# A change to a kernel

A Trainium2 kernel in raw Bass. Each change is traced through the code before it is run; then its result is given, and at the end why.

## The inputs

From the reference program:

~~~python
kernel_name = 'mk_conv_attn_hybrid_d2_conv_nchw128_r2_bd0cf8'
~~~

The reference program's inputs, by name, type and shape:

~~~text
x: float32 [16, 64, 56, 56]
L0_conv_w2: float32 [64, 64, 1, 3]
L0_conv_p6w: float32 [1, 64, 7, 1]
L0_conv_w7: float32 [64, 1, 1, 5]
L0_conv_w8: float32 [64, 1, 5, 5]
L0_conv_p9w: float32 [1, 1, 7, 64]
L1_attn_mask: bool [4, 2048]
L1_attn_wq_w: float32 [1024, 64]
L1_attn_wq_b: float32 [1024]
L1_attn_wk_w: float32 [1024, 64]
L1_attn_wk_b: float32 [1024]
L1_attn_wv_w: float32 [1024, 64]
L1_attn_wv_b: float32 [1024]
L1_attn_dense_w: float32 [64, 1024]
L1_attn_dense_b: float32 [64]
L1_ffn_gate_w: float32 [32, 64]
L1_ffn_gate_b: float32 [32]
L1_ffn_weight1: float32 [32, 65, 256]
L1_ffn_weight2: float32 [32, 257, 64]
~~~

## The kernel

This version passes the check below. Parts that the changes do not touch are left out, as marked.

~~~python
import math
import concourse.bass as bass
from concourse import mybir
from contextlib import ExitStack
F32, F16, BF16 = mybir.dt.float32, mybir.dt.float16, mybir.dt.bfloat16
ALU = mybir.AluOpType
ACT = mybir.ActivationFunctionType
AX = mybir.AxisListType
P = 128
IMAGES, C, H, W = 16, 64, 56, 56
S = H * W
PAIRS = IMAGES // 2
HEADS = 16
FEAT = HEADS * C
NCHUNK = FEAT // P
ROWS = 8
PIX = ROWS * W
NPIX = S // PIX
TILES = (S + P - 1) // P
LAST = S - (TILES - 1) * P
GROUP = 2 * PIX // P
GROUPS = [(g, min(GROUP, TILES - g)) for g in range(0, TILES, GROUP)]
NG = len(GROUPS)
SUB = PIX // 2
COLGROUP = 8
STEPS = 2 * NPIX
EXPERTS, HIDDEN = 32, 256
PADH, PITCH = H + 8, W + 6
GSIZE = 4 + PADH * PITCH + 8
PADH2, PADW2 = H + 6, W + 4
SPLIT = PITCH // 2
COLS = SPLIT + 6
HALFP = 2 * H
COLGROUPS = [(g, min(COLGROUP, COLS - g)) for g in range(0, COLS, COLGROUP)]
STRIP = 32
TURN = STRIP // 2
# ... lines 37 to 43 stand in the diff
SCALE_TILES = [None, None, 9, 10]
SPLIT_TILES = [None, None, 11, 12]
UTS_TILES = [None, 2, 13, 15]
DIAGONALS = 8
HALVES = (slice(0, C), slice(C, P))
CORR_SCALE = -1.0 / math.sqrt(S * 7 * C)
# ... lines 50 to 62 stand in the diff
CONV_PARTS += [((H - ROWS, H - ROWS // 2), ROWS // 2)]
def slot_of_step(j, lag):
    return j >= lag and (j - lag) % 4 == 0 and (j - lag) // 4 < STEPS
def tile_rows(t):
    return LAST if t == TILES - 1 else P
class Signal:
    def __init__(self, sem, per_pair, setup=0, unit=1):
        self.sem, self.per, self.setup, self.unit = sem, per_pair, setup, unit
    def first(self, n):
        return self.sem, n * self.unit
    def at(self, pair, n):
        return self.sem, pair * (self.per * self.unit) + (self.setup + n) * self.unit
    def after(self, n):
        return self.sem, (self.setup + PAIRS * self.per + n) * self.unit
def program(nc, x, w2, p6w, w7, w8, p9w, wq_w, wq_b, wk_w, wk_b, wv_w, wv_b, dense_w, dense_b,
# ... lines 78 to 80 left out
    with ctx:
# ... lines 82 to 84 left out
        def signal(name, per_pair=0, setup=0, unit=1):
            return Signal(ctx.enter_context(nc.semaphore(name)), per_pair, setup, unit)
        arena = sb("arena", [P, S + GSIZE + PADH2 * PADW2])
        X = arena[:, 0:S]
        G = arena[:, S:S + GSIZE]
        def g_window(row, col, rows):
            at = 4 + row * PITCH + col
            return G[:, at:at + rows * PITCH].rearrange("p (h w) -> p h w", w=PITCH)[:, :, 0:W]
        T2 = arena[:, S + GSIZE:].rearrange("p (h w) -> p h w", w=PADW2)
        QSIZE = NCHUNK * PIX
        region = sb("region", [P, COLS * P + 2 * S])
        Q = [region[:, i * QSIZE:(i + 1) * QSIZE].rearrange("p (c n) -> p c n", n=PIX) for i in range(3)]
        UCOL = region[:, 0:COLS * P].rearrange("p (j c) -> p j c", c=P)
        un1 = region[:, 0:TILES * P]
        E = region[:, QSIZE:QSIZE + 2 * FEAT].rearrange("p (b f) -> p b f", b=2)
# ... lines 100 to 104 left out
        Y = sb("Y", [P, S])
# ... lines 106 to 113 left out
        U2 = plane[:, :]
        small = sb("small", [P, S])
        MW = [small[:, i * FEAT:(1 + i) * FEAT].rearrange("p (c o) -> p c o", o=P) for i in range(2)]
        KK = [small[:, 2 * FEAT + i * NCHUNK * STRIP:2 * FEAT + (i + 1) * NCHUNK * STRIP]
# ... lines 118 to 123 stand in the diff
        D7 = sb("D7", [P, C])
        W2T = sb("W2T", [P, 3, P])
        P9T = sb("P9T", [P, 7, C])
        L10 = sb("L10", [P, 7, C])
# ... lines 128 to 137 left out
        DS = sb("DS", [P, PIX])
        OS = sb("OS", [P, 2, PIX])
# ... lines 140 to 143 left out
        W8C = sb("W8C", [P, 25])
# ... lines 145 to 149 left out
        BS = sb("BS", [P, NPIX, 6])
# ... lines 151 to 159 left out
        def front_uses(first=0):
            return [(("t2", n), misc()) for n in range(first, NPIX)]
        def back_uses(routing):
            uses = [(("ucol", g), misc()) for g in range(len(COLGROUPS))]
            uses += [("t3", "D")]
            uses += [(("wt", g), misc()) for g in range(2)] if routing else []
            uses += [("t3t", misc())] + ([("pool", "E")] if routing else [])
            for g in range(NG):
                uses += [(("conv", g), misc())]
                uses += [(("yt", g - 1), misc())] if g in (1, 2) else []
                uses += [(("uts", i, 0), misc()) for i in range(2)] if g == 2 else []
            return uses
        def pair_uses(last):
            uses = []
            for k in range(KTILES):
                uses += [(("kp", k), "AB"[k % 2])]
                uses += [(("yt", YT_TILES.index(k)), "C")] if k in YT_TILES else []
                uses += [(("kv", 0, 0), "C")] if k == 2 else []
                if k in UTS_TILES:
                    uses += [(("uts", i, UTS_TILES.index(k)), "DE"[i]) for i in range(2)]
                uses += [("gmean", "D")] if k == MEAN_TILE and not last else []
                uses += [("gvar", "E")] if k == VAR_TILE and not last else []
                uses += [(("kv", 1, 0), "D"), (("kv", 1, 1), "E")] if k == TILES else []
# ... lines 183 to 194 stand in the diff
            return uses + ([(("wt", g), misc()) for g in range(2)] + [("pool", "D")] if last
                           else back_uses(True))
        final_uses = [("hid", "A")] + [(("eo", g), "BC"[g % 2]) for g in range(2)]
        final_uses += [(("add", q, n), "ABC"[(q * NPIX + n) % 3]) for q in range(PAIRS) for n in range(NPIX)]
        spans = {
            "setup": [(k, misc()) for k in ("wk", "wq", "wd", "vd", "w2", "gw")]
            + [("gmean", misc()), ("gvar", misc())] + front_uses() + back_uses(False),
            "loop": pair_uses(False), "last": pair_uses(True), "final": final_uses}
        order, base = {}, {}
        count = dict.fromkeys("ABCDE", 0)
        for span, uses in spans.items():
            base[span] = dict(count)
            for key, a in uses:
                count[a] += 1
                order[span, key] = (a, count[a] - base[span][a])
            if span == "loop":
                per_pair = {a: count[a] - base[span][a] for a in "ABCDE"}
                count = {a: base[span][a] + (PAIRS - 1) * per_pair[a] for a in "ABCDE"}
# ... lines 213 to 215 left out
        class Here:
            def __init__(self, span, pair=0):
                self.span, self.pair = span, pair
            def value(self, a, n):
                if self.span == "loop":
                    return self.pair * per_pair[a] + (base["loop"][a] + n)
                return base[self.span][a] + n
            def area(self, key):
                return ps[order[self.span, key][0]]
            def room(self, key):
                a, n = order[self.span, key]
                return emptied_s[a].sem, self.value(a, n - 1 + spare[a])
            def filled(self, key):
                a, n = order[self.span, key]
                return filled_s[a].sem, self.value(a, n)
            def emptied(self, key):
                a, n = order[self.span, key]
                return emptied_s[a].sem, self.value(a, n + spare[a])
            def all_emptied(self, keys):
                return list({order[self.span, k][0]: self.emptied(k) for k in keys}.values())
            def all_before(self, which="ABC"):
                return [(emptied_s[a].sem, self.value(a, spare[a])) for a in which]
            def fill(self, key):
                return filled_s[order[self.span, key][0]].sem, 1
            def empty(self, key):
                return emptied_s[order[self.span, key][0]].sem, 1
# ... lines 242 to 245 left out
        def passed(eng):
            eng.sem_inc(waits_passed.sem, 1)
        loaded = signal("loaded", setup=1, unit=16 * 26)
        zeroed = signal("zeroed", setup=1)
        vstep = signal("vstep", per_pair=VLOOP, setup=VSETUP)
        prepared = signal("prepared", setup=4)
        x_loaded = signal("x_loaded", 1, unit=16)
# ... lines 253 to 258 stand in the diff
        ln2_sums = signal("ln2_sums", NG)
        ln2_std = signal("ln2_std", NG)
        un1_ready = signal("un1_ready", NG)
        un2_ready = signal("un2_ready", NG)
        u_high = signal("u_high", NG)
        u_split = signal("u_split", NG)
# ... lines 265 to 267 left out
        q_used = signal("q_used", 3 * STEPS)
        eq_ready = signal("eq_ready", 4 * STEPS)
        recip_ready = signal("recip_ready", STEPS)
        gstep = signal("gstep", 3 * STEPS)
        split_ready = signal("split_ready", STEPS)
# ... lines 273 to 277 left out
        w_stored = signal("w_stored", 1, setup=1, unit=16)
# ... lines 279 to 320 left out
        def _(sp):
# ... lines 322 to 338 left out
            sp.dma_start(X, x_v[0:P, :]).then_inc(x_loaded.sem, 16)
            sp.wait_ge(*zeroed.first(1))
# ... lines 341 to 344 left out
            def pair_of_images(here):
# ... lines 346 to 349 left out
                if here.span == "loop":
                    sp.dma_start(X, x_v[bass.ds((pair + 1) * P, P), :]).then_inc(x_loaded.sem, 16)
                else:
                    sp.dma_start(W1S, weight1.rearrange("e d h -> d e h")).then_inc(w1_loaded.sem, 16)
                sp.wait_ge(*here.emptied(("fold", NPIX - 1)))
# ... lines 355 to 362 left out
            end = Here("final")
            def last_load(k):
# ... lines 365 to 367 left out
                if k == BACK:
                    sp.wait_ge(*end.emptied("hid"))
# ... lines 370 to 378 left out
            sp.wait_ge(*Here("last").emptied("pool"))
# ... lines 380 to 391 left out
            for first, half in ((0, C), (2, 0), (4, C), (6, 0)):
                for i in range(2):
                    at, qs = half + i * EXPERTS, slice(first, first + 2)
                    sp.dma_start(OD[at:at + EXPERTS, qs, i * C:(i + 1) * C],
                                 o_v[i][:, qs]).then_inc(od_loaded.sem, 16)
            for k in range(PAIRS):
                b, n = last_buffer(k)
                q = LAST_ORDER[k]
                for w in end.all_emptied([("add", k, n) for n in range(NPIX)]):
                    sp.wait_ge(*w)
                sp.dma_start(out_v[q * P:(q + 1) * P, :], LT[b]).then_inc(last_out[b].sem, 16)
                if 2 <= k < PAIRS - BACK + 1:
                    last, turns = last_buffer(k - 1)
                    sp.wait_ge(*last_out[last].after(turns))
# ... lines 406 to 409 left out
        def _(pool):
# ... lines 411 to 422 left out
            pool.wait_ge(*loaded.first(1))
            def pair_of_images(here):
                pair = here.pair
                for k in range(KTILES):
                    i, t = divmod(k, TILES)
# ... lines 428 to 430 left out
                        pool.wait_ge(*products_done(k - 3, here))
                    r = tile_rows(t)
                    pool.tensor_tensor(
                        out=UA[0:r, k % 3], op=ALU.mult,
# ... lines 435 to 441 stand in the diff
                    passed(pool)
                    parts = RS3[:, s % 2]
                    pool.tensor_copy(parts, RR[:, 1]).then_inc(gstep.sem, 1)
                    pool.wait_ge(*gstep.at(pair, 3 * s + 1))
                    pool.tensor_tensor(out=RR[:, 2], in0=RR[:, 1], in1=parts,
                                       op=ALU.subtract).then_inc(gstep.sem, 1)
                    pool.wait_ge(*gstep.at(pair, 3 * s + 2))
                    passed(pool)
                    pool.tensor_copy(parts[32:64], RR[32:64, 2])
                    pool.tensor_copy(parts[64:96], RR[64:96, 2]).then_inc(gstep.sem, 1)
# ... lines 452 to 457 stand in the diff
            pool.wait_ge(*Here("last").emptied("pool"))
            pool.memset(OD, 0.0).then_inc(od_zeroed.sem, 1)
        @block.scalar
        def _(act):
            act.wait_ge(*zeroed.first(1))
            act.wait_ge(*loaded.first(1))
# ... lines 464 to 467 left out
            def front(here, chunks):
                for n in chunks:
                    key = ("t2", n)
                    act.wait_ge(*here.filled(key))
                    act.activation(T2[:, 3 + n * ROWS:3 + (n + 1) * ROWS, 2:2 + W],
                                   here.area(key)[:, 0:PIX].rearrange("p (h w) -> p h w", w=W),
                                   ACT.Copy).then_inc(*here.empty(key))
            def tokens(here, which, g):
                key, (t, m) = ({1: "yt", 2: "yt2"}[which], g), GROUPS[g]
                act.wait_ge(*here.filled(key))
                src = here.area(key)[:, 0:m * P].rearrange("p (t c) -> p t c", c=P)
                full = m if g < NG - 1 else m - 1
                ins = act.activation(UT[which][:, t:t + full, :], src[:, 0:full], ACT.Copy)
                if full < m:
                    ins = act.activation(UT[which][0:LAST, t + full, :], src[0:LAST, full], ACT.Copy)
                ins.then_inc(*here.empty(key))
            def deviations(sums, std, pair, g):
                act.wait_ge(*sums.at(pair, g + 1))
                act.activation(ST[:, g % 2, 2, :], ST[:, g % 2, 1, :], ACT.Sqrt, scale=1.0 / C,
                               bias=EPS[:, 0:1])\
                    .then_inc(std.sem, 1)
            def high_part(pair, g):
                t, m = GROUPS[g]
                act.wait_ge(*un1_ready.at(pair, g + 1))
                act.activation(UHL[:, 2 * t:2 * t + 2 * m, 0, :], UN[1][:, 2 * t:2 * t + 2 * m, :], ACT.Copy)\
                    .then_inc(u_high.sem, 1)
            def split_tokens(here, g):
                for i in range(2):
# ... lines 496 to 498 left out
                    act.activation(UTS[i][:, t * P:t * P + n], here.area(key)[:, 0:512].bitcast(F16)[:, 0:n],
                                   ACT.Copy).then_inc(*here.empty(key))
            def routing_weights(here):
                for g in range(2):
# ... lines 503 to 506 left out
                    ins = act.activation(WT[:, 16 * g:16 * g + full, :], src[:, 0:full], ACT.Copy)
                    if full < m:
                        ins = act.activation(WT[0:LAST, 16 * g + full, :], src[0:LAST, full], ACT.Copy)
                    ins.then_inc(*here.empty(key))
            def back(here, pair, routing):
                for g, (j, m) in enumerate(COLGROUPS):
                    key = ("ucol", g)
                    act.wait_ge(*here.filled(key))
                    act.activation(UCOL[0:HALFP, j:j + m, :],
                                   here.area(key)[0:HALFP, 0:m * P].rearrange("p (j c) -> p j c", c=P),
                                   ACT.Copy).then_inc(*here.empty(key))
# ... lines 518 to 524 left out
                    deviations(ln1_sums, ln1_std, pair, g)
                    high_part(pair, g)
            def shares(here):
                act.wait_ge(*lmax_ready.at(here.pair, 1))
                act.activation(EW, LG, ACT.Exp, bias=MX[:, 8:9], accum_out=MX[:, 9:10])\
# ... lines 530 to 535 stand in the diff
                    wide = FEAT // (1 + i)
                    act.wait_ge(*here.filled(key))
                    act.activation(AT[i][:, b * wide:(b + 1) * wide], here.area(key)[:, 0:wide], ACT.Copy)\
                        .then_inc(*here.empty(key))
            def pair_of_images(here):
                pair = here.pair
                for k in range(KTILES):
                    r = tile_rows(k % TILES)
                    act.wait_ge(*here.filled(("kp", k)))
                    act.activation(E[0:r, k % 2], here.area(("kp", k))[0:r, :], ACT.Exp,
# ... lines 546 to 555 left out
                    if k == VAR_TILE and here.span == "loop":
# ... lines 557 to 559 left out
                products_out(here, 1)
                for j in range(ALL_SLOTS):
                    if j < SLOTS:
                        key = ("qp", *divmod(j, 4))
                        act.wait_ge(*here.filled(key))
# ... lines 565 to 570 stand in the diff
                        deviations(ln2_sums, ln2_std, pair, LN2_SLOTS[j - 5])
                    if here.span == "loop" and j in FRONT_SLOTS:
                        front(here, [FRONT_SLOTS[j]])
                deviations(ln2_sums, ln2_std, pair, NG - 1)
                for g, (t, m) in enumerate(GROUPS):
                    key, n = ("u2", g), min(S - t * P, m * P)
                    act.wait_ge(*here.filled(key))
                    act.activation(U2[:, t * P:t * P + n], here.area(key)[:, 0:n], ACT.Copy)\
                        .then_inc(*here.empty(key))
                for n in range(NPIX):
                    key = ("lg", n)
                    act.wait_ge(*here.filled(key))
                    act.activation(LG[:, n * PIX:(n + 1) * PIX], here.area(key)[0:C, 0:PIX], ACT.Identity,
                                   bias=GBC[:, 0:1]).then_inc(*here.empty(key))
                if here.span == "loop":
# ... lines 586 to 589 left out
            start = Here("setup")
            act.wait_ge(*zeroed.first(2))
            group_norm(start)
            front(start, range(NPIX))
            back(start, 0, False)
            with act.Fori(0, PAIRS - 1) as pair:
                pair_of_images(Here("loop", pair))
            pair_of_images(Here("last", PAIRS - 1))
            end = Here("final")
            act.wait_ge(*end.filled("hid"))
            act.activation(HID, end.area("hid")[:, :].rearrange("p (a e b) -> p a e b", a=2, b=IMAGES),
                           ACT.Gelu).then_inc(*end.empty("hid"))
        @block.vector
        def _(dve):
            links = [0]
            now = [vstep.first]
# ... lines 606 to 611 left out
            dve.wait_ge(*zeroed.first(1))
            dve.wait_ge(*loaded.first(1))
# ... lines 614 to 633 left out
            for m in range(3):
                rows = slice(32 * m, 32 * m + 32)
                for j in range(2):
# ... lines 637 to 639 left out
                    link(dve.tensor_tensor(out=SEL[:, j, m, j, :].rearrange("p (g c h) -> p g c h", g=2, h=2),
                                           in0=rows_of_heads[:, 0, 0:2], in1=rows_of_heads[:, 1, 0:2],
                                           op=ALU.add))
            turns = IDN[:, :].rearrange("p (j a r) -> p j a r", a=2, r=TURN)
            link(dve.tensor_tensor(out=FOLD[:, :].rearrange("p (j r) -> p j r", r=TURN),
                                   in0=turns[:, :, 0], in1=turns[:, :, 1], op=ALU.add))
            link(dve.tensor_copy(BD[:, :, P], IDN[:, C - 1:C].broadcast_to([P, HEADS])))
            link(dve.tensor_copy(BD[:, :, P + 1], IDN[:, P - 1:P].broadcast_to([P, HEADS])))
            start = Here("setup")
# ... lines 649 to 669 left out
            dve.wait_ge(*zeroed.first(2))
            def group_norm(pair, n):
                if n == 0:
                    dve.wait_ge(*x_loaded.at(pair, 1))
                dve.bn_stats(out=BS[:, n, :], in_=X[:, n * PIX:(n + 1) * PIX]).then_inc(stats.sem, 1)
                if n == NPIX - 1:
                    dve.wait_ge(*stats.at(pair, NPIX))
                    passed(dve)
                    dve.bn_aggr(out=MV[:, 0:2], in_=BS[:, :, :]).then_inc(gn_mean.sem, 1)
            def group_norm_variance(here):
# ... lines 680 to 683 left out
                dve.tensor_tensor(out=MV[:, 5:6], in0=MV[:, 4:5], in1=MV[:, 1:2], op=ALU.add)\
                    .then_inc(*here.empty("gmean"))
            def group_norm_apply(here):
                dve.wait_ge(*here.emptied("gvar"))
                link(dve.reciprocal(MV[:, 7:8], MV[:, 6:7]))
# ... lines 689 to 707 stand in the diff
                        window, w = T2[:, row + 3:row + rows + 3, k:k + W], W7C
                        if k == 0:
                            for at in here.all_emptied([("t2", n) for n in range(2 * g, min(2 * g + 2, NPIX))]):
                                dve.wait_ge(*at)
                    chunk = X[:, row * W:(row + rows) * W].rearrange("p (h w) -> p h w", w=W)
                    dve.scalar_tensor_tensor(out=chunk, in0=window, scalar=w[:, k:k + 1], in1=chunk,
                                             op0=ALU.mult, op1=ALU.add).then_inc(taps_done.sem, 1)
                piece[0] = end
            def taps(here):
# ... lines 717 to 724 left out
                dve.tensor_tensor(out=L10[:, 3, :], in0=L10[:, 3, :], in1=D7[:, :], op=ALU.add)\
# ... lines 726 to 733 left out
            def conv_residual(here, pair, g):
                key, (parts, rows) = ("conv", g), CONV_PARTS[g]
                dve.wait_ge(*here.filled(key))
                if g == 0:
                    dve.wait_ge(*(taps_done.first(FIRST_PIECES) if here.span == "setup"
                                  else taps_done.at(pair, PIECES)))
                for b, row in enumerate(parts):
                    cut = slice(row * W, (row + rows) * W)
                    for i in range(2):
                        ins = dve.tensor_tensor(
                            out=Y[HALVES[i], cut], in0=here.area(key)[HALVES[i ^ b], i * 512:i * 512 + rows * W],
                            in1=X[HALVES[i], cut], op=ALU.add)
                ins.then_inc(*here.empty(key))
            def norm_part(here, which, sums, g, part):
                t, m = GROUPS[g]
                u = UN[which][:, 2 * t:2 * t + 2 * m, :]
                st = ST[:, g % 2, :, 0:2 * m]
                if part == 0:
                    dve.wait_ge(*here.emptied(({1: "yt", 2: "yt2"}[which], g)))
                    link(dve.tensor_reduce(out=st[:, 0], in_=u, axis=AX.X, op=ALU.add))
                    link(dve.tensor_scalar(st[:, 3], st[:, 0], 1.0 / C, None, ALU.mult))
                elif part == 1:
                    link(dve.tensor_tensor(out=u, in0=u, in1=st[:, 3].unsqueeze(2).broadcast_to([P, 2 * m, C]),
                                           op=ALU.subtract))
                elif part == 2:
                    link(dve.tensor_tensor(out=SQ[:, 0:2 * m, :], in0=u, in1=u, op=ALU.mult))
                else:
                    dve.tensor_reduce(out=st[:, 1], in_=SQ[:, 0:2 * m, :], axis=AX.X, op=ALU.add)\
                        .then_inc(sums.sem, 1)
            def norm_sums(here, which, sums, g):
                for part in range(4):
                    norm_part(here, which, sums, g, part)
            def norm_scale(which, std, pair, g):
                t, m = GROUPS[g]
                u = UN[which][:, 2 * t:2 * t + 2 * m, :]
# ... lines 769 to 780 left out
                dve.tensor_tensor(out=UHL[:, 2 * t:2 * t + 2 * m, 1, :], op=ALU.subtract,
                                  in0=UN[1][:, 2 * t:2 * t + 2 * m, :],
                                  in1=UHL[:, 2 * t:2 * t + 2 * m, 0, :]).then_inc(u_split.sem, 1)
            def routing(here):
# ... lines 785 to 790 stand in the diff
                    .then_inc(l2_ready.sem, 1)
            def shares(here):
                dve.wait_ge(*exp_ready.at(here.pair, 2))
                link(dve.tensor_tensor(out=EW, in0=EW, in1=L2, op=ALU.subtract))
# ... lines 795 to 803 left out
            def back(here, pair, before):
                if before is not None:
                    routing(here)
                    depthwise(here, pair, 7)
                    shares(here)
                if before is not None:
                    depthwise(here, pair, PIECES)
                else:
                    depthwise(here, pair, 51)
                taps(here)
                if before is None:
                    depthwise(here, pair, PIECES)
# ... lines 816 to 818 left out
                for g in range(NG):
# ... lines 820 to 824 left out
            def k_features(here, k):
# ... lines 826 to 831 left out
                dve.scalar_tensor_tensor(out=KT[0:r, k % 3], in0=E[0:r, k % 2], scalar=1.0,
# ... lines 833 to 846 left out
            def q_features(here, s, cc):
                n, key = 4 * s + cc, ("qp", s, cc)
                dve.wait_ge(*eq_ready.at(here.pair, n + 1))
                if s >= 3:
                    dve.wait_ge(*(here.filled(("out", s - 3)) if cc == 3
                                  else q_used.at(here.pair, 3 * (s - 3) + cc + 1)))
                dve.scalar_tensor_tensor(
                    out=Q[s % 3][:, 2 * cc:2 * cc + 2, :], in0=EQ[:, cc % 2], scalar=1.0,
                    in1=here.area(key)[:, :].rearrange("p (c n) -> p c n", c=2)[:, :, 0:PIX],
                    op0=ALU.min, op1=ALU.max).then_inc(*here.empty(key))
            def q_scale(here, s, cc):
                key = ("rb", s, cc)
                q = Q[s % 3][:, 2 * cc:2 * cc + 2, :]
                dve.wait_ge(*here.filled(key))
                dve.tensor_tensor(out=q, in0=q, op=ALU.mult,
                                  in1=here.area(key)[:, :].rearrange("p (c n) -> p c n", c=2)[:, :, 0:PIX])\
                    .then_inc(*here.empty(key))
            def den_parts(here, s):
                n = s // 2
                dve.wait_ge(*here.filled(("den", s)))
                dve.tensor_tensor(out=DS[:, :], in0=here.area(("den", s))[:, 0:PIX],
                                  in1=CST[:, n * PIX:(n + 1) * PIX], op=ALU.mult)\
                    .then_inc(*here.empty(("den", s)))
            def den_guard(here, s):
                dve.wait_ge(*here.filled(("dsum", s)))
                dve.tensor_scalar(RR[:, 0], here.area(("dsum", s))[0:96, 0:SUB], DEN_EPS, None, ALU.add)\
                    .then_inc(*here.empty(("dsum", s)))
            def den_reciprocal(here, s):
                dve.wait_ge(*here.emptied(("dsum", s)))
                if s >= 1:
                    dve.wait_ge(*split_ready.at(here.pair, s))
                dve.reciprocal(RR[:, 1], RR[:, 0]).then_inc(recip_ready.sem, 1)
            def out_parts(here, s):
                n = s // 2
                dve.wait_ge(*here.filled(("out", s)))
                dve.tensor_tensor(out=OS[:, s % 2], in0=here.area(("out", s))[:, 0:PIX],
                                  in1=CST[:, n * PIX:(n + 1) * PIX], op=ALU.mult)\
                    .then_inc(*here.empty(("out", s)))
            def out_residual(here, n):
                cut = slice(n * PIX, (n + 1) * PIX)
                dve.wait_ge(*here.filled(("fold", n)))
                dve.scalar_tensor_tensor(out=Y[:, cut], in0=here.area(("fold", n))[:, 0:PIX],
                                         scalar=DBC[:, 0:1], in1=Y[:, cut], op0=ALU.add, op1=ALU.add)\
                    .then_inc(*here.empty(("fold", n)))
            def pair_of_images(here):
                pair = here.pair
                conv = here.span == "loop"
                for k in range(KTILES):
# ... lines 895 to 902 left out
                    if conv and STATS_TILE <= k < STATS_TILE + NPIX:
# ... lines 904 to 906 left out
                    if conv and k == NORM_TILE:
                        group_norm_apply(here)
                    if conv and k > NORM_TILE:
                        depthwise(here, pair + 1, K_PIECES)
# ... lines 911 to 936 stand in the diff
                    depthwise(here, pair + 1, FRONT_PIECES)
                if here.span == "loop":
                    back(here, pair + 1, pair)
                else:
# ... lines 941 to 943 left out
            for n in range(NPIX):
# ... lines 945 to 949 left out
            with dve.Fori(0, PAIRS - 1) as pair:
                links[0] = piece[0] = 0
                now[0] = lambda n: vstep.at(pair, n)
                pair_of_images(Here("loop", pair))
# ... lines 954 to 956 left out
            pair_of_images(Here("last", PAIRS - 1))
            end = Here("final")
            dve.memset(ONES, 1.0).then_inc(ones_ready.sem, 1)
            for g in range(2):
                dve.wait_ge(*end.filled(("eo", g)))
                dve.tensor_copy(EO[:, 16 * g:16 * g + 16, :],
                                end.area(("eo", g))[0:IMAGES, :].rearrange("p (e o) -> p e o", o=C))\
                    .then_inc(*end.empty(("eo", g)))
            for k in range(PAIRS):
# ... lines 966 to 968 left out
                for n in range(NPIX):
                    key, cut = ("add", k, n), slice(n * PIX, (n + 1) * PIX)
                    dve.wait_ge(*end.filled(key))
                    dve.tensor_tensor(out=LT[b][:, cut], in0=end.area(key)[:, 0:PIX], in1=LT[b][:, cut],
                                      op=ALU.add).then_inc(*end.empty(key))
        @block.tensor
        def _(pe):
            pe.wait_ge(*zeroed.first(1))
            pe.wait_ge(*loaded.first(1))
            start = Here("setup")
            for m, (n, w) in enumerate((("wk", "k"), ("wq", "q"))):
                pe.wait_ge(*prepared.first(m + 1))
# ... lines 981 to 987 left out
            pe.wait_ge(*prepared.first(4))
            pe.wait_ge(*start.emptied("wd"))
# ... lines 990 to 1004 left out
            pe.wait_ge(*start.emptied("gw"))
            def group_norm(here, pair, key):
                pe.wait_ge(*(gn_mean.at(pair, 1) if key == "gmean" else here.emptied("gmean")))
# ... lines 1008 to 1011 left out
            def front(here, pair, chunks):
                for n in chunks:
                    if n == 0:
                        pe.wait_ge(*g_ready.at(pair, 1))
                    key = ("t2", n)
                    pe.wait_ge(*here.room(key))
                    for k in range(3):
                        ins = pe.matmul(here.area(key)[:, 0:PIX], W2T[:, k, :],
                                        g_window(4 + n * ROWS, k - 1, ROWS), start=k == 0, stop=k == 2)
# ... lines 1021 to 1038 left out
            def turned_correlations(here):
                pe.wait_ge(*here.emptied("t3"))
                pe.wait_ge(*here.room("t3t"))
                passed(pe)
# ... lines 1043 to 1047 left out
            def conv(here, g):
                key, (parts, rows) = ("conv", g), CONV_PARTS[g]
                pe.wait_ge(*here.room(key))
                passed(pe)
                first = here.span == "setup"
                def quarters(weights, window, start, stop):
                    for b, row in enumerate(parts):
                        for i in range(2):
                            ins = pe.matmul(here.area(key)[HALVES[i ^ b], i * 512:i * 512 + rows * W],
                                            weights[HALVES[i]], window(row)[HALVES[i]], start=start, stop=stop)
                    return ins
                for j in range(DIAGONALS if first else 0):
                    k = 25 - DIAGONALS + j
                    quarters(DIAG[:, j, :], lambda row: g_window(row + 2 * (k // 5), 2 * (k % 5) - 4, rows),
                             j == 0, False)
                if g == 0:
                    pe.wait_ge(*here.emptied("t3t"))
                    for w in here.all_emptied([("t2", m) for m in range(NPIX)]):
                        pe.wait_ge(*w)
                    passed(pe)
                for k in range(7):
                    ins = quarters(L10[:, k, :], lambda row: T2[:, row + k:row + k + rows, 2:2 + W],
                                   k == 0 and not first, k == 6)
                ins.then_inc(*here.fill(key))
            def to_tokens(here, which, g):
                key, (t, m) = ({1: "yt", 2: "yt2"}[which], g), GROUPS[g]
                pe.wait_ge(*here.room(key))
                passed(pe)
# ... lines 1076 to 1079 left out
            def split_tokens(here, pair, g):
                pe.wait_ge(*u_split.at(pair, g + 1))
                for i in range(2):
                    key, (t, m) = ("uts", i, g), GROUPS[g]
                    pe.wait_ge(*here.room(key))
                    passed(pe)
# ... lines 1086 to 1091 left out
            def routing_weights(here):
                pe.wait_ge(*w_ready.at(here.pair, 1))
                for g in range(2):
                    key = ("wt", g)
                    pe.wait_ge(*here.room(key))
                    passed(pe)
# ... lines 1098 to 1127 left out
            def k_project(here, k):
# ... lines 1129 to 1134 left out
                for n in range(2):
                    cut = slice(n * 512, (n + 1) * 512)
# ... lines 1137 to 1140 left out
            def k_products(here, k):
# ... lines 1142 to 1146 left out
                pe.wait_ge(*here.emptied(("kp", k)))
# ... lines 1148 to 1158 left out
            def head_matrices(here, i):
                for b in range(1 + i):
                    pe.wait_ge(*here.emptied(("kv", i, b)))
# ... lines 1162 to 1180 left out
            def q_denominators(here, s, g):
                key, i = ("den", s), s % 2
                if g == 0:
                    pe.wait_ge(*here.room(key))
                    if s < 2:
                        for w in here.all_emptied([("m", i, 0), ("m", i, 1)]):
                            pe.wait_ge(*w)
                        passed(pe)
                for w in here.all_emptied([("qp", s, 2 * g), ("qp", s, 2 * g + 1)]):
                    pe.wait_ge(*w)
                for j in range(STRIPS):
                    c = STRIPS * g + j
                    ins = pe.matmul(here.area(key)[j * STRIP:(j + 1) * STRIP, 0:PIX], KK[i][:, c, :],
                                    Q[s % 3][:, c, :], start=g == 0, stop=g == 1)
                if g == 1:
                    ins.then_inc(*here.fill(key))
            def q_sums(here, s):
                key = ("dsum", s)
                pe.wait_ge(*here.emptied(("den", s)))
# ... lines 1200 to 1205 left out
            def q_broadcast(here, s, cc):
                key = ("rb", s, cc)
                pe.wait_ge(*split_ready.at(here.pair, s + 1))
                pe.wait_ge(*here.room(key))
                for a in range(2):
                    c = 2 * cc + a
                    for j in range(2):
                        at = a * 512 + j * SUB
                        ins = pe.matmul(here.area(key)[:, at:at + SUB],
                                        SELB[:, j, 2 * c:2 * c + 2, :].rearrange("p h c -> p (h c)"),
                                        RS3[:, s % 2], start=True, stop=True)
                ins.then_inc(*here.fill(key))
            def q_output(here, s, cc):
# ... lines 1219 to 1221 left out
                pe.wait_ge(*here.emptied(("rb", s, cc)))
                for c in (2 * cc, 2 * cc + 1):
                    ins = pe.matmul(here.area(key)[:, 0:PIX], MW[i][:, c, :], Q[s % 3][:, c, :],
# ... lines 1225 to 1229 left out
            def q_fold(here, n):
                key = ("fold", n)
                pe.wait_ge(*here.emptied(("out", 2 * n + 1)))
                pe.wait_ge(*here.room(key))
                for i in range(2):
                    ins = pe.matmul(here.area(key)[i * C:(i + 1) * C, 0:PIX], FOLD[:, :], OS[:, i],
                                    start=True, stop=True)
                ins.then_inc(*here.fill(key))
            def pair_of_images(here):
# ... lines 1239 to 1241 left out
                for k in range(KTILES + 2):
# ... lines 1243 to 1250 left out
                    if here.span == "loop" and k == MEAN_TILE:
                        group_norm(here, pair + 1, "gmean")
                    if here.span == "loop" and k == VAR_TILE:
                        group_norm(here, pair + 1, "gvar")
# ... lines 1255 to 1281 stand in the diff
                    pe.wait_ge(*here.room(key))
                    passed(pe)
                    for a in range(m):
                        r = tile_rows(t + a)
# ... lines 1286 to 1288 left out
                for w in here.all_emptied([("u2", g) for g in range(NG)]):
                    pe.wait_ge(*w)
                for n in range(NPIX):
                    key = ("lg", n)
                    pe.wait_ge(*here.room(key))
                    pe.matmul(here.area(key)[0:C, 0:PIX], GWT[:, :], U2[:, n * PIX:(n + 1) * PIX],
                              start=True, stop=True).then_inc(*here.fill(key))
                if here.span == "loop":
# ... lines 1297 to 1302 left out
            front(start, 0, range(NPIX))
            back(start, 0, False)
            with pe.Fori(0, PAIRS - 1) as pair:
                pair_of_images(Here("loop", pair))
            pair_of_images(Here("last", PAIRS - 1))
            end = Here("final")
            pe.wait_ge(*w1_loaded.after(1))
            pe.wait_ge(*end.room("hid"))
            pe.wait_ge(*Here("last").emptied("pool"))
            for e in range(EXPERTS):
                for a in range(2):
                    col = (a * EXPERTS + e) * IMAGES
                    ins = pe.matmul(end.area("hid")[:, col:col + IMAGES], W1S[:, e, a * P:(a + 1) * P],
                                    PT[:, e, :], start=True, stop=True)
            ins.then_inc(*end.fill("hid"))
            pe.wait_ge(*end.emptied("hid"))
            pe.wait_ge(*ones_ready.after(1))
            pe.wait_ge(*w2_loaded.after(1))
            for g in range(2):
                key = ("eo", g)
                pe.wait_ge(*end.room(key))
                for e in range(16 * g, 16 * g + 16):
                    dst = end.area(key)[0:IMAGES, e % 16 * C:(e % 16 + 1) * C]
# ... lines 1326 to 1328 left out
                ins.then_inc(*end.fill(key))
            pe.wait_ge(*od_loaded.after(1))
            for k in range(PAIRS):
# ... lines 1332 to 1335 left out
                for n in range(NPIX):
                    key = ("add", k, n)
                    pe.wait_ge(*end.room(key))
                    pe.matmul(end.area(key)[:, 0:PIX], OD[:, LAST_ORDER[k], :],
                              LFULL[b][:, n * PIX:(n + 1) * PIX], start=True, stop=True)\
                        .then_inc(*end.fill(key))
# ... lines 1342 to 1379 left out
~~~

## The check

Each version is built for the chip and then run in the instruction-level simulator with its race detector on. The run must end, and the outputs must be finite and agree with the reference within bounds. A version can fail by a data race, a semaphore race, a deadlock, NaN or inf, wrong values, a read of memory that it has not written, or a refusal by the build. The simulator fills memory that was never written with NaN and refuses most reads of bytes that still belong to an earlier tile.

## Change 1, to the kernel above

~~~diff
--- before.py
+++ after.py
@@ -37,7 +37,10 @@
 STRIPS = P // STRIP
 KTILES = 2 * TILES
 TAPS = [(8, k) for k in range(25)] + [(7, k) for k in (0, 1, 3, 4)]
-PIECES = len(TAPS) * NG
+POOL_UNITS = 2
+POOL_PIECES = 25 * POOL_UNITS
+DVE_PIECES = 25 * (NG - POOL_UNITS)
+PIECES = DVE_PIECES + (len(TAPS) - 25) * NG
 YT_TILES = [None, None, 0, 1]
 SUM_TILES = [None, None, 0, 4]
 STD_TILE = 8
@@ -50,13 +53,14 @@
 FIRST_TAPS = TAPS[:25 - DIAGONALS] + TAPS[25:]
 FIRST_PIECES = len(FIRST_TAPS) * NG
 STATS_TILE, MEAN_TILE, CENTRE_TILE, VAR_TILE, NORM_TILE = 3, 12, 13, 15, 16
-K_PIECES, FRONT_PIECES, Q_PIECES, DRAIN_PIECES = 1, 8, (1, 0, 1, 1), 2
+K_PIECES, FRONT_PIECES, Q_PIECES, DRAIN_PIECES = 1, PIECES, (1, 0, 0, 1), 1
+PRODUCT_SLOT, POOL_LAG = 3, 4
 SLOTS = 4 * STEPS
-DEN_LAG, SUM_LAG, RB_LAG, OUT_LAG, PARTS_LAG, FOLD_LAG = 4, 5, 8, 9, 13, 18
+DEN_LAG, SUM_LAG, RECIP_LAG, RB_LAG, OUT_LAG, PARTS_LAG, FOLD_LAG = 4, 5, 6, 8, 9, 13, 18
 FOLD_SLOTS = {8 * n + FOLD_LAG: n for n in range(NPIX)}
-FRONT_SLOTS = {SLOTS + 2 + n: n for n in range(NPIX)}
-LN2_SLOTS = {28: 0, 44: 1, 60: 2, 68: 3}
-ALL_SLOTS = 69
+FRONT_SLOTS = {SLOTS + 1 + n: n for n in range(NPIX)}
+LN2_SLOTS = {27: 0, 43: 1, 59: 2, 67: 3}
+ALL_SLOTS = 68
 BACK = 4
 LN_EPS, GN_EPS, DEN_EPS = 1e-5, 1e-5, 1e-5
 CONV_PARTS = [((2 * g * ROWS, (2 * g + 1) * ROWS), ROWS) for g in range(NG - 1)]
@@ -118,6 +122,7 @@
               .rearrange("p (c m) -> p c m", m=STRIP) for i in range(2)]
         uhl = UHL[:, :, :, :].rearrange("p g s c -> p (g s c)")
         L2 = uhl.bitcast(F32)[0:C, 0:S]
+        PRODUCT = [uhl.bitcast(F32)[:, i * 2 * PIX:(i + 1) * 2 * PIX] for i in range(3)]
         EQ = sb("EQ", [P, 2, 2, PIX])
         WKH, WKL, WQH, WQL = (sb(n, [P, FEAT], F16) for n in ("WKH", "WKL", "WQH", "WQL"))
         BD = sb("BD", [P, HEADS, P + 2])
@@ -183,12 +188,12 @@
             uses += [(("m", i, g), misc()) for i in range(2) for g in range(2)]
             for j in range(ALL_SLOTS):
                 uses += [(("qp", *divmod(j, 4)), "AB"[j % 2])] if j < SLOTS else []
-                uses += [(("fold", FOLD_SLOTS[j]), "C")] if j in FOLD_SLOTS else []
-                uses += [(("yt2", LN2_SLOTS[j]), "C")] if j in LN2_SLOTS else []
+                uses += [(("fold", FOLD_SLOTS[j]), "E")] if j in FOLD_SLOTS else []
+                uses += [(("yt2", LN2_SLOTS[j]), "A")] if j in LN2_SLOTS else []
                 uses += [(("rb", *divmod(j - RB_LAG, 4)), "C")] if 0 <= j - RB_LAG < SLOTS else []
                 uses += [(("dsum", (j - SUM_LAG) // 4), "E")] if slot_of_step(j, SUM_LAG) else []
                 uses += [(("den", (j - 2) // 4), "E")] if slot_of_step(j, 2) else []
-                uses += [(("t2", FRONT_SLOTS[j]), "E")] if j in FRONT_SLOTS and not last else []
+                uses += [(("t2", FRONT_SLOTS[j]), "BA"[j % 2])] if j in FRONT_SLOTS and not last else []
                 uses += [(("out", (j - OUT_LAG) // 4), "D")] if slot_of_step(j, OUT_LAG) else []
             uses += [(("u2", g), misc()) for g in range(NG)]
             uses += [(("lg", n), misc()) for n in range(NPIX)]
@@ -253,6 +258,8 @@
         stats = signal("stats", NPIX)
         gn_mean = signal("gn_mean", 1)
         g_ready = signal("g_ready", 1)
+        product_ready = signal("product_ready", POOL_PIECES, setup=-POOL_PIECES)
+        pool_taps = signal("pool_taps", POOL_PIECES, setup=-POOL_PIECES)
         taps_done = signal("taps_done", PIECES, setup=FIRST_PIECES - PIECES)
         ln1_sums = signal("ln1_sums", NG)
         ln1_std = signal("ln1_std", NG)
@@ -435,7 +442,15 @@
                         in0=UN[1][0:r, 2 * t + i:2 * t + i + 1, :].broadcast_to([r, 2, C]),
                         in1=CS[0:r, t, :].unsqueeze(2).broadcast_to([r, 2, C]),
                     ).then_inc(ua_ready.sem, 1)
-                for s in range(STEPS):
+                def tap_sum(m):
+                    cut = slice(m % POOL_UNITS * 2 * PIX, (m % POOL_UNITS + 1) * 2 * PIX)
+                    if m >= POOL_UNITS:
+                        pool.wait_ge(*pool_taps.at(pair + 1, m - POOL_UNITS + 1))
+                        passed(pool)
+                    pool.wait_ge(*product_ready.at(pair + 1, m + 1))
+                    pool.tensor_tensor(out=X[:, cut], in0=X[:, cut], in1=PRODUCT[m % 3],
+                                       op=ALU.add).then_inc(pool_taps.sem, 1)
+                def split(s):
                     pool.wait_ge(*recip_ready.at(pair, s + 1))
                     if s >= 2:
                         pool.wait_ge(*here.filled(("rb", s - 2, 3)))
@@ -452,6 +467,13 @@
                     pool.wait_ge(*gstep.at(pair, 3 * s + 3))
                     pool.tensor_tensor(out=parts[64:96], in0=RR[64:96, 2], in1=parts[64:96],
                                        op=ALU.subtract).then_inc(split_ready.sem, 1)
+                    pool.wait_ge(*split_ready.at(pair, s + 1))
+                    passed(pool)
+                for j in range(SLOTS + POOL_LAG):
+                    if slot_of_step(j, RECIP_LAG + 1):
+                        split((j - RECIP_LAG - 1) // 4)
+                    if here.span == "loop" and POOL_LAG <= j < POOL_LAG + POOL_PIECES:
+                        tap_sum(j - POOL_LAG)
             with pool.Fori(0, PAIRS - 1) as pair:
                 pair_of_images(Here("loop", pair))
             pair_of_images(Here("last", PAIRS - 1))
@@ -530,6 +552,15 @@
                     .then_inc(exp_ready.sem, 1)
                 act.wait_ge(*l2_ready.at(here.pair, 1))
                 act.activation(L2, L2, ACT.Exp, bias=MX[:, 8:9]).then_inc(exp_ready.sem, 1)
+            def tap_product(here, pair, m):
+                g, k = m % POOL_UNITS, m // POOL_UNITS
+                if m == 0:
+                    act.wait_ge(*g_ready.at(pair, 1))
+                if m >= 3:
+                    act.wait_ge(*pool_taps.at(pair, m - 2))
+                act.activation(PRODUCT[m % 3].rearrange("p (h w) -> p h w", w=W),
+                               g_window(2 * g * ROWS + 2 * (k // 5), 2 * (k % 5) - 4, 2 * ROWS),
+                               ACT.Copy, scale=W8C[:, k:k + 1]).then_inc(product_ready.sem, 1)
             def products_out(here, i):
                 for b in range(1 + i):
                     key = ("kv", i, b)
@@ -565,6 +596,8 @@
                         act.activation(EQ[:, j % 2], here.area(key)[:, :]
                                        .rearrange("p (c n) -> p c n", c=2)[:, :, 0:PIX],
                                        ACT.Exp, bias=NEG1[:, 0:1]).then_inc(eq_ready.sem, 1)
+                    if here.span == "loop" and PRODUCT_SLOT <= j < PRODUCT_SLOT + POOL_PIECES:
+                        tap_product(here, pair + 1, j - PRODUCT_SLOT)
                     if j in LN2_SLOTS:
                         tokens(here, 2, LN2_SLOTS[j])
                     if j - 5 in LN2_SLOTS:
@@ -689,19 +722,28 @@
                 dve.tensor_scalar(g_window(4, 0, H), X.rearrange("p (h w) -> p h w", w=W),
                                   MV[:, 2:3], MV[:, 7:8], ALU.subtract, ALU.mult).then_inc(g_ready.sem, 1)
             piece = [0]
-            def depthwise(here, pair, count):
+            def depthwise(here, pair, count, limit=PIECES):
                 first = here.span == "setup"
-                taps = FIRST_TAPS if first else TAPS
-                end = min(piece[0] + count, len(taps) * NG)
+                end = min(piece[0] + count, FIRST_PIECES if first else limit)
                 for m in range(piece[0], end):
-                    (which, k), g = taps[m // NG], m % NG
+                    if first:
+                        (which, k), g = FIRST_TAPS[m // NG], m % NG
+                        if m >= NG:
+                            dve.wait_ge(*taps_done.first(m - NG + 1))
+                    elif m < DVE_PIECES:
+                        which, k, g = 8, m // (NG - POOL_UNITS), POOL_UNITS + m % (NG - POOL_UNITS)
+                        if m >= NG - POOL_UNITS:
+                            dve.wait_ge(*taps_done.at(pair, m - (NG - POOL_UNITS) + 1))
+                    else:
+                        (which, k), g = TAPS[25 + (m - DVE_PIECES) // NG], (m - DVE_PIECES) % NG
+                        if m == DVE_PIECES:
+                            dve.wait_ge(*pool_taps.at(pair, POOL_PIECES))
+                        if m >= DVE_PIECES + NG or g >= POOL_UNITS:
+                            dve.wait_ge(*taps_done.at(pair, m - NG + 1))
+                    if m == 0:
+                        dve.wait_ge(*g_ready.at(pair, 1))
                     row = 2 * g * ROWS
                     rows = min(2 * ROWS, H - row)
-                    if m >= NG:
-                        dve.wait_ge(*(taps_done.first(m - NG + 1) if first
-                                      else taps_done.at(pair, m - NG + 1)))
-                    elif m == 0:
-                        dve.wait_ge(*g_ready.at(pair, 1))
                     if which == 8:
                         window, w = g_window(row + 2 * (k // 5), 2 * (k % 5) - 4, rows), W8C
                     else:
@@ -785,6 +827,9 @@
                 for w in here.all_emptied([("lg", n) for n in range(NPIX)]):
                     dve.wait_ge(*w)
                 passed(dve)
+                if here.span == "loop":
+                    dve.wait_ge(*pool_taps.at(here.pair + 1, POOL_PIECES))
+                    passed(dve)
                 link(dve.max(out=MX[:, 0:8], in_=LG))
                 dve.tensor_scalar(MX[:, 8:9], MX[:, 0:1], -1.0, None, ALU.mult).then_inc(lmax_ready.sem, 1)
                 dve.match_replace(out=L2, in_to_replace=MX[:, 0:8], in_values=LG, imm_value=LOW)\
@@ -911,26 +956,28 @@
                 for i in range(2):
                     head_matrices(here, i)
                 for j in range(ALL_SLOTS):
+                    if 1 <= j <= SLOTS:
+                        q_features(here, *divmod(j - 1, 4))
                     if slot_of_step(j, PARTS_LAG):
                         out_parts(here, (j - PARTS_LAG) // 4)
+                    if 0 <= j - RB_LAG < SLOTS:
+                        q_scale(here, *divmod(j - RB_LAG, 4))
                     if j in FOLD_SLOTS:
                         out_residual(here, FOLD_SLOTS[j])
-                    if 0 <= j - RB_LAG < SLOTS:
-                        q_scale(here, *divmod(j - RB_LAG, 4))
-                    if j < SLOTS:
-                        q_features(here, *divmod(j, 4))
                     if slot_of_step(j, DEN_LAG):
                         den_parts(here, (j - DEN_LAG) // 4)
                     if slot_of_step(j, SUM_LAG):
                         den_guard(here, (j - SUM_LAG) // 4)
-                        den_reciprocal(here, (j - SUM_LAG) // 4)
+                    if slot_of_step(j, RECIP_LAG):
+                        den_reciprocal(here, (j - RECIP_LAG) // 4)
                     for part in range(4):
                         if j - 1 - part in LN2_SLOTS:
                             norm_part(here, 2, ln2_sums, LN2_SLOTS[j - 1 - part], part)
                     if j - 6 in LN2_SLOTS:
                         norm_scale(2, ln2_std, pair, LN2_SLOTS[j - 6]).then_inc(un2_ready.sem, 1)
                     if conv:
-                        depthwise(here, pair + 1, Q_PIECES[j % 4] if j < SLOTS else DRAIN_PIECES)
+                        depthwise(here, pair + 1, Q_PIECES[j % 4], DVE_PIECES) if j < SLOTS + POOL_LAG else \
+                            depthwise(here, pair + 1, DRAIN_PIECES)
                 norm_sums(here, 2, ln2_sums, NG - 1)
                 norm_scale(2, ln2_std, pair, NG - 1).then_inc(un2_ready.sem, 1)
                 if conv:
@@ -1255,27 +1302,24 @@
                 for i in range(2):
                     head_matrices(here, i)
                 for j in range(ALL_SLOTS):
-                    scaled, late = 0 <= j - RB_LAG < SLOTS, j in FOLD_SLOTS or j in LN2_SLOTS
                     if j < SLOTS:
                         q_project(here, *divmod(j, 4))
+                    if 0 <= j - RB_LAG < SLOTS:
+                        q_broadcast(here, *divmod(j - RB_LAG, 4))
                     if j in FOLD_SLOTS:
                         q_fold(here, FOLD_SLOTS[j])
                     if j in LN2_SLOTS:
                         to_tokens(here, 2, LN2_SLOTS[j])
-                    if scaled and not late:
-                        q_broadcast(here, *divmod(j - RB_LAG, 4))
                     if slot_of_step(j, SUM_LAG):
                         q_sums(here, (j - SUM_LAG) // 4)
-                    if slot_of_step(j, 2):
-                        q_denominators(here, (j - 2) // 4, 0)
                     if slot_of_step(j, DEN_LAG):
                         q_denominators(here, (j - DEN_LAG) // 4, 1)
                     if here.span == "loop" and j in FRONT_SLOTS:
                         front(here, pair + 1, [FRONT_SLOTS[j]])
                     if 0 <= j - OUT_LAG < SLOTS:
                         q_output(here, *divmod(j - OUT_LAG, 4))
-                    if scaled and late:
-                        q_broadcast(here, *divmod(j - RB_LAG, 4))
+                    if slot_of_step(j, 2):
+                        q_denominators(here, (j - 2) // 4, 0)
                 for g, (t, m) in enumerate(GROUPS):
                     key = ("u2", g)
                     pe.wait_ge(*un2_ready.at(pair, g + 1))
~~~

### Trace

1. Hunks in order.
- Constants: `POOL_UNITS` 2, `POOL_PIECES` 50, `DVE_PIECES` 50, `PIECES` 66.
- Slots: `RECIP_LAG` 6, fronts at 57..63, `LN2_SLOTS` 27, 43, 59, 67, `ALL_SLOTS` 68.
- `PRODUCT`: three fp32 buffers over UHL.
- PSUM areas: fold C to E, yt2 C to A, t2 E to A/B.
- Signals `product_ready`, `pool_taps`.
- Pool: `tap_sum` between `split` steps, writing X. Scalar engine: `tap_product`.
- Vector engine: `depthwise` split by unit; routing gains a `pool_taps` wait; q loop reordered, `q_features` one slot later.
- Tensor engine: q loop reordered; `late` removed.

2. Sizes. S is 3136, TILES 25, GROUP 7, so NG is 4 with groups of 7, 7, 7, 4 tiles. `UHL[:, 2t:2t+2m, s, :]` spans 50*2*64 = 6400 fp16, or 3200 fp32. Three products need 3*896 = 2688. A product views as 16 rows of 56, matching `g_window(..., 2 * ROWS)`. The largest window starts at row 16+8 = 24, and column -4 starts at offset 0, so it is in bounds. The ACTIVATE takes its scale as a `[P,1]` SBUF operand, which the Trainium skill's ScalarE page allows. Pool touches only X and PRODUCT, both SBUF.

3. Semaphore bases. `pool_taps.at(pair + 1, n)` is (pair+1)*50 - 50 + n = pair*50 + n, so the first trip starts from 0. For `taps_done`, setup is 84 - 66 = 18, and `at(1, 66)` is 66+18+66 = 150 = 84+66. Both agree with one producer counting upwards.

4. Product ring. Does the Scalar engine overwrite a product in use? For m=3 it waits `pool_taps.at(pair, m - 2)`, value 1, which is sum 0, the user of buffer 0. For m=49 it waits for sum 46, and 46%3 = 49%3. Pool waits `product_ready` m+1, and for its own X chain m-1 sums: m=2 waits for sum 0, same unit. The ring closes.

5. UHL's other owners. Transposes of UHL finish by k=15; the Scalar engine's own `split_tokens` copies consume their results before the first product at j=3. Later, `match_replace(out=L2` follows `dve.wait_ge(*pool_taps.at(here.pair + 1, POOL_PIECES))`. No overlap is seen.

6. X and G. Units 0 and 1 (columns 0..1791) belong to Pool, 2 and 3 to the Vector engine until piece 50, where `if m == DVE_PIECES` waits for all 50 sums. Pieces 52 and 53 wait for `m - NG + 1` = 49 and 50, the last tap-8 pieces of units 2 and 3. The count of tap-8 pieces by the drain is capped by `DVE_PIECES`. Before Pool first writes X, product 0 waited for `g_ready`, after the normalisation read X. Closed.

7. Is there a cycle? For step s: den half 1 at j=4s+4 needs `q_features` 4s+3, done first in vector slot 4s+4. Guard is at 4s+5, reciprocal 4s+6, Pool split 4s+7, broadcast 4s+8, ahead of the scale in the same slot. Pool's sums before `split(s)` reach m=4s+2, needing a product from scalar slot 4s+5, whose EQ needs only earlier slots. At j=18 the tensor engine issues broadcast, fold, then den 4; the vector slot runs features 17, scale 10, residual 0, which frees E for den 4. E's listed order (fold, dsum, den) matches issue order. No cycle appears.

8. At j=59 the A list is yt2 then t2, and `to_tokens` precedes `front`; both are emptied by the Scalar engine in that order. Fronts 57..63 feed `depthwise` pieces at 60..63 with t2 up to 2g+1 already issued. This holds too.

9. Now the moved tags: which waits leave with them? `to_tokens(here, 2, g)` reads Y, and the Vector engine writes Y in `out_residual`, whose increment is `here.empty(("fold", n))`. The call site has no wait for the fold. Inside, the printed waits are `pe.wait_ge(*here.room(key))` followed by `passed(pe)`. Before the change fold and yt2 both used C, so room on C counted the emptying of the fold. That was the order between writer and reader.

10. Does A still supply it? Slot 27, group 0 (n=0,1): the previous A use is qp 26, emptied by `q_features` in vector slot 27, after `out_residual` 1 in slot 26. Covered. Slot 43: qp 42 is emptied in vector slot 43, after residual 3 in slot 42. Covered.

11. Slot 59, group 2: tiles 14..20 are pixels 1792..2687, n=4 and 5. Fold 5 is issued at j=58. In the loop, the previous A use is t2 at j=57, emptied by the Scalar engine; in the last pair it is qp 54, emptied in vector slot 55. Neither follows residual 5 in vector slot 58. Could the broadcast at j=59 cover it? Its room on C counts rb 50, scaled in slot 58 before `out_residual`. It does not cover.

12. Slot 67, group 3: tiles 21..24 are pixels 2688..3135, exactly n=6. Fold 6 is issued at j=66, waiting for out 13's parts. At 67 room on A counts t2 of j=63, or yt2 of j=59 in the last pair, both Scalar engine empties. Broadcasts end at 63 and outputs at 64, so no other wait intervenes. The transposes follow the fold matmuls directly, while the residual cannot start until those matmuls finish. The read therefore tends to come before the write.

13. Lines 1076 to 1079 of `to_tokens` are left out: four lines that also hold the transposes and the fill. They follow `passed(pe)`; a fold wait there cannot be excluded, but none is printed. The Trainium skill's overview states that engines run in parallel and synchronize only through semaphores, so issue position orders nothing here.

14. Weighing. The product ring, X split and slot order close. The unclosed access is the Y read at slots 59 and 67, whose order came from the shared area C and went with the move to A. It is met in the first loop trip, as an unordered write and read of Y, ahead of any wrong value. The forecast is a data race, tempered by the unseen lines.

Verdict before the run: it fails with a data race (chance of passing: 24 in 100).

### Result

The version failed with a data race.

~~~text
RaceCondition: Single-core race (core 0)
READ(Y) without proper synchronization with prior op WRITE(Y) which is DVE instruction #535, but this READ is only synchronized with DVE instructions through #534.
Prior Instruction I-4532 : DVE TensorScalarPtr wait:S[ps_E_filled]>=R[DVE_tmp_4529] out=[dt.float32@Y_set+2240:[[3136, 128], [1, 448]]] in=[dt.float32@ps_E_set:[[512, 128], [1, 448]], dt.float32@DBC_set:[[1, 128], [1, 1]], dt.float32@Y_set+2240:[[3136, 128], [1, 448]]] op0=AluOpType.add reverse0=False op1=AluOpType.add reverse1=False apply_transpose=False is_tensor_scalar_addr=False is_scalar_tensor_tensor=True is_tensor_tensor_scan=False negate_second_output=False  update:S[ps_E_emptied]++1
Current Instruction I-8428 :  PE Matmult out=[dt.float32@ps_A_set+384:[[1024, 128], [1, 128]]] in=[dt.float32@IDN_set:[[128, 128], [1, 128]], dt.float32@Y_set+2176:[[3136, 128], [1, 128]]] start_tensor_calc=True stop_tensor_calc=True is_transpose=True tile_size=(128, 128) tile_position=(0, 0) 
Prior Instruction Traceback:
  File 
~~~

## Trying a fix

Steps 9 to 12 found this: the message's read of Y+2176 into `ps_A` is tile 17 of group 2 at slot 59, and its write at Y+2240 filled from `ps_E` is residual 5, instruction #535. Group 3 has the same gap with fold 6.

~~~diff
--- before.py
+++ after.py
@@ -1310,4 +1310,5 @@
                         q_fold(here, FOLD_SLOTS[j])
                     if j in LN2_SLOTS:
+                        pe.wait_ge(*here.emptied(("fold", min(2 * LN2_SLOTS[j] + 1, NPIX - 1))))
                         to_tokens(here, 2, LN2_SLOTS[j])
                     if slot_of_step(j, SUM_LAG):
~~~

Groups 0 to 3 now wait for residuals 1, 3, 5 and 6, the last writers of their pixels. Those residuals stand in vector slots 26, 42, 58 and 66, one before each read, and need no later tensor work, so no cycle shows. The E count is raised there by the Vector engine in listed order, and `passed(pe)` still follows. The remaining risk is a second fault in the reordered loops or left-out lines. Chance of passing: 76 in 100.

The patched version passed the check.

The run confirms that waiting for residuals 5 and 6 leaves no race that the simulator sees; the patched version was not run on a chip. The patch cures the fault. For groups 0 and 1 the wait only repeats an order that room on A already gave (step 10). At slots 59 and 67 it puts back the order that the shared area C gave before the change. No run tested the wait at slot 67 alone.

## Why change 1 failed

The deciding rule is the Trainium skill's overview: engines run in parallel and synchronise only through semaphores, so a vector slot number orders nothing for the tensor engine. Before the change fold and yt2 shared area "C", and `pe.wait_ge(*here.room(key))` for yt2 also counted the fold's emptying. A chip could therefore transpose Y before the residual is added (not run).

The trace in hindsight. The forecast was right, and by the real cause: steps 9 to 11 name the lost area order, the exact pair, and the C room that stops short of the residual. Those deciding steps hold.

Step 13 rested on left-out lines of `to_tokens`; the message settles that they hold no wait that orders this write. The message names no trip. Step 12's second place, slot 67 against fold 6, is not reported; the patched version waits there for fold 6, because min(7, 6) = 6.

To carry over. When a change moves PSUM uses to other areas, list which SBUF accesses were ordered only by the old area's emptied count, and check for each group, the last ones included, whether the emptying that the new area's room counts still comes after the write, or another wait orders the two.
